# A change to a kernel

A Trainium2 kernel in raw Bass. Each change is traced through the code before it is run; then its result is given, and at the end why.

## The inputs

From the reference program:

~~~python
kernel_name = 'mk_decoder_preln_d1_seqx_r4_0f9587'
~~~

The reference program's inputs, by name, type and shape:

~~~text
x: float32 [4, 512, 512]
ctx_512: float32 [4, 512, 128]
L0_attn_wq_w: float32 [512, 512]
L0_attn_wq_b: float32 [512]
L0_attn_wk_w: float32 [512, 128]
L0_attn_wk_b: float32 [128]
L0_attn_wv_w: float32 [512, 128]
L0_attn_wv_b: float32 [128]
L0_attn_o_w: float32 [512, 512]
L0_attn_o_b: float32 [512]
L0_xattn_W: float32 [1, 256]
L0_xattn_b: float32 [1]
L0_ffn_gate_w: float32 [8, 512]
L0_ffn_w1: float32 [8, 512, 704]
L0_ffn_w2: float32 [8, 352, 512]
L0_ffn_sw1: float32 [352, 512]
L0_ffn_sw2: float32 [352, 512]
L0_ffn_sw3: float32 [512, 352]
~~~

## The kernel

This version passes the check below. Parts that the changes do not touch are left out, as marked.

~~~python
from contextlib import ExitStack
import concourse.bass as bass
from concourse import mybir
F32 = mybir.dt.float32
F16 = mybir.dt.float16
BF16 = mybir.dt.bfloat16
I32 = mybir.dt.int32
U32 = mybir.dt.uint32
ALU = mybir.AluOpType
ACT = mybir.ActivationFunctionType
AX = mybir.AxisListType
B, T, D = 4, 512, 512
P = 128
NT = T // P
KC = D // P
HEADS, KVH, DK = 16, 4, 32
REP = HEADS // KVH
CTX = 128
NE, FF = 8, 352
TOK = B * T
TT = TOK // P
RT = (2 * TOK + NE * (P - 1)) // P
ST = TT // 2
FCH = [(0, 128), (128, 128), (256, 96)]
W1N = KC * 2 * FF
W2N = len(FCH) * D
WN = 2 * (W1N + W2N)
WSCALE = 256.0
EPS = 1e-5
MAGIC = 0x5F3759DF
NEWTON = 13
N_LN = 2 + NEWTON
N_ROPE = 4 * 5
N_AFTER = 2 * N_LN + 2 + NT
SLAB = 3
ARENA = 9552
NPAR = 8
PAIRS = KVH * NT * 2
CHUNK = [4, 0, 1, 2, 3]
PROJ_BANK = [6, 7, 6, 7, 6]
V_BANK = [7, 6]
GROUP_BANK = [4, 6, 4, 6]
OUT_BANK = [5, 7, 5, 7]
ROW_BANK = [0, 2, 6]
XT_BANK = [6, 7, 0, 1]
NQKV = D + 2 * P
def wait_apart(eng, sem, value, carrier):
    eng.wait_ge(sem, value)
    if not isinstance(value, int):
        eng.sem_inc(carrier, 1)
class Chain:
    def __init__(self, eng, sem, base=0):
        self.eng, self.sem, self.base, self.n = eng, sem, base, 0
    def link(self, ins, carrier=None):
        self.n += 1
        ins.then_inc(self.sem, 1)
        if carrier is None:
            self.eng.wait_ge(self.sem, self.base + self.n)
        else:
            wait_apart(self.eng, self.sem, self.base + self.n, carrier)
def decoder_kernel(nc, x, ctx, wq, wk, wv, bqk, bv, wo, bo, wi, wj, b_x, gate, w1, w2, cosT, sinT,
# ... lines 62 to 65 left out
    SC = float(DK) ** -0.5
    with ExitStack() as stack:
        def sb(name, shape, dt):
            return stack.enter_context(nc.sbuf_tensor(name, shape, dt))
        def sem(name):
            return stack.enter_context(nc.semaphore(name))
        W = sb("W", [P, (NE + 1) * WN], F16)
# ... lines 73 to 77 left out
        def take(where, n):
            o = used[where]
            used[where] = o + n
            assert used[where] <= ((NE + 1) * WN // 2 if where == "w" else ARENA), (where, used)
            return (Wf if where == "w" else arena)[:, o:o + n]
        def take16(where, n):
            return take(where, n // 2).bitcast(F16)
# ... lines 85 to 87 left out
        stats2 = take("w", NT * 6).rearrange("p (t s) -> p t s", t=NT)
        mv2 = take("w", NT * 2).rearrange("p (t s) -> p t s", t=NT)
        nw = take("w", 16).rearrange("p (k t) -> p k t", k=4)
        nw2 = take("w", 16).rearrange("p (k t) -> p k t", k=4)
        sib = take("w", 4)
        lnA = take("w", 4)
        lnB = take("w", 4)
        bx_sb = take("w", 2)
        xb = take("w", NT * D).rearrange("p (t d) -> p t d", t=NT)
# ... lines 97 to 106 left out
        sin_sb = take("w", T)
        th = take("w", NT * T).rearrange("p (t m) -> p t m", t=NT)
        wo_stage = th
        Qst = take16("w", HEADS * T).rearrange("p (h t) -> p h t", h=HEADS)
        qk_hi = take16("w", 5 * T).rearrange("p (c t) -> p c t", c=5)
        qk_lo = take16("w", 5 * T).rearrange("p (c t) -> p c t", c=5)
        ctx_sb = take("w", NT * CTX).rearrange("p (t d) -> p t d", t=NT)
        ctxT = take("w", T)
        bo_sb = take("w", D)
        bv_sb = take("w", P)
        wj_sb = take("w", P)
        V = take("w", NT * P).rearrange("p (t d) -> p t d", t=NT)
        ones32 = take("w", DK)
        mk = take("w", P // 2).bitcast(BF16)
        identb = take("w", P // 2).bitcast(BF16)
        m = take("w", NT * HEADS).rearrange("p (t h) -> p t h", t=NT)
        bqk_sb = take("w", 6)
        wi_sb = take("w", 2)
        x2 = take("a", NT * D).rearrange("p (t d) -> p t d", t=NT)
        xr = take("a", NT * D).rearrange("p (t d) -> p t d", t=NT)
        Kst = take16("a", KVH * T).rearrange("p (c t) -> p c t", c=KVH)
        qb = take("a", 2 * T).rearrange("p (s t) -> p s t", s=2)
        t1 = take("a", 2 * T).rearrange("p (s t) -> p s t", s=2)
        sh = take("a", T)
        rot = take("a", T)
        recip = rot
        Vn = sh.rearrange("p (t d) -> p t d", t=NT)
        zero = take("a", D)
        nm_hi = take16("a", T)
        nm_lo = take16("a", T)
        ps = stack.enter_context(nc.psum_tensor("ps", [P, 8, 512], F32))
        consts_ok = sem("consts_ok")
        zero_ok = sem("zero_ok")
        zeroed = sem("zeroed")
# ... lines 141 to 150 left out
        nm_in = sem("nm_in")
        st_out = sem("st_out")
        xn_ok = sem("xn_ok")
        xt_ok = sem("xt_ok")
# ... lines 155 to 183 left out
        x3_ok = sem("x3_ok")
        h3_ok = sem("h3_ok")
# ... lines 186 to 235 left out
        def takeb(n):
            o = ub["o"]
            ub["o"] = o + n
            assert ub["o"] <= ARENA, ub["o"]
            return arena[:, o:o + n]
# ... lines 241 to 259 left out
        LG = lsr[:, 0:TT * NE].rearrange("p (t e) -> p t e", t=TT)
        sidx = lsr[:, TT * NE:2 * TT * NE].bitcast(U32).rearrange("p (t e) -> p t e", t=TT)
        R = lsr[:, 2 * TT * NE:].rearrange("p (t e) -> p t e", t=TT)
        cmt = lsr[:, 0:RT * NE].rearrange("p (i e) -> p i e", i=RT)
        EX = takeb(TT * NE).rearrange("p (t e) -> p t e", t=TT)
# ... lines 265 to 285 left out
        def static(v):
            return isinstance(v, int)
        def w_cols(off, o, n, rows_=P):
            return W[0:rows_, off + o:off + o + n] if static(off) else W[0:rows_, bass.ds(off + o, n)]
        def dram_rows(t_, base, n=P):
            return t_[base:base + n, :] if static(base) else t_[bass.ds(base, n), :]
        def pipeline(eng, base, n, step):
            loops = max(0, (n - 6) // 2) if n > ST else 0
            first = 4 if loops else 0
            for i in range(first):
                step(i, (i + base) % 2, i // 2)
            if loops:
                with eng.Fori(0, loops) as j:
                    step(j * 2 + 4, 0, j + 2)
                    step(j * 2 + 5, 1, j + 2)
            for i in range(first + 2 * loops, n + 2):
                step(i, (i + base) % 2, i // 2)
        def batches(eng, stage_fn):
            stage_fn(0)
            with eng.Fori(1, B - 2) as b:
                stage_fn(b)
            stage_fn(B - 2)
            stage_fn(B - 1)
        def has(b, ahead):
            return not static(b) or 0 <= b + ahead < B
        first_rows = -(-(WN // 2) // D)
        units_at = ((), (0, 1), (2,), (3, 4), (5,), (6, 7), (8,), (9,), (10,), (11,))
        halves = ((0, 0, W1N, 2 * FF), (W1N, 2 * W1N, W2N, D))
        block = stack.enter_context(nc.Block())
        @block.sync
        def _(sp):
            def load_x(b):
                sp.wait_ge(xt_ok, b * NT)
                sp.dma_start(xb, dram_rows(x_rows, b * T, T).rearrange("(t p) d -> p t d", p=P)).then_inc(x_in, 16)
            def load_ctx(b):
                sp.wait_ge(ctxT_ps, b)
                sp.dma_start(ctx_sb, dram_rows(ctx_rows, b * T, T).rearrange("(t p) d -> p t d", p=P))\
                    .then_inc(ctx_ld, 16)
            def load_stacks(b):
                sp.wait_ge(pair_ok, 2 * PAIRS * b)
                sp.wait_ge(rope_ok, 5 * b + 1)
                for c in range(KVH):
                    k_hi, k_lo = qk_hi[32 * c:32 * c + 32, 4, :], qk_lo[32 * c:32 * c + 32, 4, :]
                    for at, src in ((0, k_hi), (32, k_hi), (64, k_lo)):
                        sp.dma_start(Kst[at:at + 32, c, :], src).then_inc(kst_in, 16)
                sp.wait_ge(rope_ok, 5 * b + 5)
                for r in range(REP):
                    q_hi, q_lo = qk_hi[32 * r:32 * r + 32, 0:4, :], qk_lo[32 * r:32 * r + 32, 0:4, :]
                    for at, src in ((0, q_hi), (32, q_lo), (64, q_hi)):
                        sp.dma_start(Qst[at:at + 32, r:HEADS:REP, :], src).then_inc(qst_in, 16)
            def load_negmax(b):
                sp.wait_ge(nmhi_ok, b + 1)
                sp.wait_ge(nmlo_ok, b + 1)
                sp.dma_start(Qst[96:97, :, :], nm_hi[0:HEADS, :]).then_inc(nm_in, 16)
                sp.dma_start(Qst[97:98, :, :], nm_lo[0:HEADS, :]).then_inc(nm_in, 16)
            def load_xr(b):
                sp.wait_ge(st_out, 16 * 2 * NT * b)
                sp.dma_start(xr, dram_rows(x_rows, b * T, T).rearrange("(t p) d -> p t d", p=P)).then_inc(xr_in, 16)
            def store_rows(b):
                for t in range(NT):
                    sp.wait_ge(x3_ok, NT * b + t + 1)
                    sp.dma_start(dram_rows(x3d, b * T + t * P), x2[:, t, :]).then_inc(st_out, 16)
                for t in range(NT):
                    sp.wait_ge(h3_ok, NT * b + t + 1)
                    sp.dma_start(dram_rows(h3d, b * T + t * P), xr[:, t, :]).then_inc(st_out, 16)
            load_x(0)
            for lo, n, src in ((0, D, wq), (D, P, wk), (D + P, P, wv)):
                sp.dma_start(wstage[:, :, lo:lo + n], src.rearrange("(k p) n -> p k n", p=P)).then_inc(wqkv_in, 16)
            for dst, src in ((bqk_sb[:, 0:5], bqk), (cos_sb, cosT), (sin_sb, sinT), (bv_sb, bv), (wj_sb, wj),
                             (wi_sb[:, 0:1], wi), (bx_sb[:, 0:1], b_x), (bo_sb, bo)):
                sp.dma_start(dst, src).then_inc(par_in, 16)
            sp.dma_start(wo_stage, wo.rearrange("(k p) n -> p k n", p=P)).then_inc(wo_in, 16)
            load_ctx(0)
            load_x(1)
            load_stacks(0)
            sp.wait_ge(zero_ok, 1)
            with sp.Fori(0, RT) as i:
                sp.dma_start(disp[bass.ds(i * P, P), :], zero).then_inc(zeroed, 16)
            def batch(b):
                load_negmax(b)
                if has(b, 2):
                    load_x(b + 2)
                if has(b, -1):
                    store_rows(b - 1)
                load_xr(b)
                if has(b, 1):
                    load_stacks(b + 1)
                    load_ctx(b + 1)
            batches(sp, batch)
            sp.wait_ge(sj_ps, B)
            sp.wait_ge(xrb_ok, NT * B)
            sp.dma_start(g_f, gate.rearrange("(k p) e -> p k e", p=P)).then_inc(g_in, 16)
            def load_rows(b):
                sp.dma_start(rows16[:, b * NT:(b + 1) * NT, :],
                             h3d[b * T:(b + 1) * T, :].rearrange("(t p) d -> p t d", p=P)).then_inc(row_in[b], 16)
            for b in range(B - 1):
                load_rows(b)
            store_rows(B - 1)
            sp.wait_ge(zeroed, 16 * RT)
            sp.wait_ge(st_out, 16 * 2 * NT * B)
            def tiles(base, n, mode):
                fb = base - TT
                first = 0 if mode == "shared" else ST
                src, src0 = (disp, 0) if mode == "routed" else (h3d, first * P)
                dst, dst0 = {"shared": (xsd, 0), "routed": (yd, 0), "final": (out_rows, first * P)}[mode]
                def load(i, slot, src=src, src0=src0):
                    if not (static(i) and i + fb < 2):
                        sp.wait_ge(bt_ps, i + (base - 1))
                    sp.dma_start(bx[:, slot, :], dram_rows(src, i * P + src0)).then_inc(b_in[slot], 16)
                def step(i, k, h):
                    if not static(i) or i + 2 < n:
                        load(i + 2, k)
                    elif mode == "routed" and i < n:
                        load(i + 2, k, h3d, (ST - n) * P)
                    if not static(i) or i >= 2:
                        sp.wait_ge(y_ok, i + (fb - 1))
                        sp.dma_start(dram_rows(dst, i * P + (dst0 - 2 * P)), yb[:, k, :]).then_inc(y_out[k], 16)
                        if mode == "final":
                            sp.wait_ge(fin_ok, i - 1)
                            sp.dma_start(out_rows[(i - 2) * P:(i - 1) * P, :], fin[:, i % 2, :])\
                                .then_inc(fin_out[i % 2], 16)
                    if mode != "routed" and i < n:
                        sp.dma_start(x3b[:, i % 2, :], x3d[(first + i) * P:(first + i + 1) * P, :])\
                            .then_inc(x3_in[i % 2], 16)
                    if mode == "final" and i < n:
                        sp.dma_start(xs[:, i % 2, :], xsd[i * P:(i + 1) * P, :]).then_inc(xs_in[i % 2], 16)
                    if mode == "shared":
                        for u in units_at[i]:
                            load_half(2 + u)
                def load_half(u):
                    if u < 2 * (NE + 1 - SLAB):
                        sp.wait_ge(wlo_ok, 2 * SLAB + u - 1)
                        s, half = SLAB + u // 2, u % 2
                        o, _, cols, r = halves[half]
                        sp.dma_start(stage[:, o:o + cols].rearrange("p (k n) -> p k n", n=r),
                                     (w1, w2)[half][s].rearrange("(k p) n -> p k n", p=P)).then_inc(stage_sp[half], 16)
                if mode != "final":
                    for i in range(2):
                        load(i, (i + base) % 2)
                if mode == "shared":
                    load_rows(B - 1)
                pipeline(sp, base, n, step)
# ... lines 428 to 438 left out
        def _(pool):
# ... lines 440 to 450 left out
            def rope_cos(b):
                for k in range(5):
                    pool.wait_ge(qb_ok, 5 * b + k + 1)
                    pool.wait_ge(rope_ok, 5 * b + max(0, k - 1))
                    pool.tensor_tensor(t1[:, k % 2, :], qb[:, k % 2, :], cos_sb, ALU.mult).then_inc(t1_ok, 1)
            def add_bias(b):
                pool.wait_ge(xr_in, 16 * b + 16)
                for t in range(NT):
                    pool.tensor_tensor(xr[:, t, :], xr[:, t, :], bo_sb, ALU.add).then_inc(xrb_ok, 1)
            def select(b):
                for u in range(PAIRS):
                    wait_apart(pool, p_ok, PAIRS * b + u + 1, pool_waits)
                    blk = pT[:, u % 4, :, 0:P]
                    pool.affine_select(out=blk, in_=blk, compare_op=ALU.is_ge, fill=0.0, base=0,
                                       pattern=[[0, 2], [1, P]], channel_multiplier=-1).then_inc(mask_ok, 1)
            def load_half(s, h):
                src = (w1, w2)[h]
                src = src[s:s + 1] if static(s) else src[bass.ds(s, 1)]
                o, _, n, r = halves[h]
                pool.dma_start(stage[:, o:o + n].rearrange("p (k n) -> p k n", n=r),
                               src.rearrange("o (k p) n -> p (o k) n", p=P)).then_inc(stage_in[h], 16)
            def low_parts(s):
                for h, (o, dst, n, _) in enumerate(halves):
                    pool.wait_ge(wst_ok, s * 2 + (h + 1))
                    pool.tensor_tensor(w_cols(s * WN, dst + n, n), stage[:, o:o + n], w_cols(s * WN, dst, n),
                                       ALU.subtract).then_inc(wlo_ok, 1)
                    pool.wait_ge(wlo_ok, s * 2 + (h + 1))
                    load_half(s + 1, h)
# ... lines 479 to 484 left out
            def batch(b):
                if has(b, 1):
                    rope_cos(b + 1)
                select(b)
                add_bias(b)
                if has(b, 1):
                    low_parts(b)
            batches(pool, batch)
            pool.wait_ge(st_out, 16 * 2 * NT * B)
            pool.memset(lt_b, 1.0).then_inc(pz, 1)
            pool.memset(on_b, 1.0).then_inc(bconst, 1)
# ... lines 496 to 525 left out
        def _(a):
            def project(b):
# ... lines 528 to 534 left out
                for k in range(5):
                    a.wait_ge(proj_ok, 7 * b + k + 1)
                    a.wait_ge(rope_ok, 5 * b + max(0, k - 1))
                    a.activation(qb[:, k % 2, :], ps[:, PROJ_BANK[k], :], ACT.Identity,
                                 bias=bqk_sb[:, CHUNK[k]:CHUNK[k] + 1], scale=1.0 / WSCALE).then_inc(qb_ok, 1)
            def context(b):
                a.wait_ge(ctxT_ps, b + 1)
                a.activation(ctxT, ps[:, 4, :], ACT.Copy).then_inc(ctxT_ok, 1)
                a.wait_ge(sj_ps, b + 1)
                a.wait_ge(sib_ok, b + 1)
                a.wait_ge(x3_ok, NT * b)
                if static(b) and b == 0:
                    a.wait_ge(wo_ok, 1)
                for t in range(NT):
                    a.activation(th[:, t, :], ps[:, 4, :], ACT.Tanh, bias=sib[:, t:t + 1], scale=0.5).then_inc(th_ok, 1)
            def negmax(b):
                a.wait_ge(mt_ps, b + 1)
                a.wait_ge(nm_in, 32 * b)
                a.activation(nm_hi[0:HEADS, :], ps[0:HEADS, 5, :], ACT.Copy, scale=-1.0).then_inc(nmhi_ok, 1)
            def exps(b):
                for u in range(PAIRS):
                    n = T - P * (u // 2 % NT)
                    a.wait_ge(pair_ok, PAIRS * (2 * b + 1) + u + 1) if static(b) else \
                        a.wait_ge(pair_ok, b * (2 * PAIRS) + (PAIRS + u + 1))
                    if not static(b) or PAIRS * b + u >= 4:
                        if static(b) or u >= 4:
                            a.wait_ge(pv_ok, PAIRS * b + (u - 3))
                        else:
                            a.wait_ge(pv_ok, PAIRS * b)
                    a.activation(pT[:, u % 4, :, 0:n], ps[:, 2 * (u % 2):2 * (u % 2) + 2, 0:n], ACT.Exp, scale=SC)\
                        .then_inc(p_ok, 1)
            def high_part(s, half):
                o, dst, n, _ = halves[half]
                if static(s) and s > SLAB:
                    a.wait_ge(stage_sp[half], (s - SLAB) * 16)
                    if s >= NE - 1:
                        a.wait_ge(sc_out[0], 32 * first_rows)
                    if s == NE:
                        a.wait_ge(sc_out[1], 32 * (TT - first_rows))
                else:
                    a.wait_ge(stage_in[half], s * 16 + 16)
                a.activation(w_cols(s * WN, dst, n), stage[:, o:o + n], ACT.Copy, scale=WSCALE).then_inc(whi_ok, 1)
            def scale_stage(s, half):
                st = stage[:, halves[half][0]:halves[half][0] + halves[half][2]]
                a.wait_ge(whi_ok, s * 2 + (half + 1))
                a.activation(st, st, ACT.Copy, scale=WSCALE).then_inc(wst_ok, 1)
            a.wait_ge(wqkv_in, 48)
            a.activation(wqkv_hi[:, :, 0:D], wstage[:, :, 0:D], ACT.Copy, scale=WSCALE)
            a.activation(wqkv_hi[:, :, D:NQKV], wstage[:, :, D:NQKV], ACT.Copy, scale=WSCALE).then_inc(wqkv_hi_ok, 1)
            project(0)
            def copy_values(b):
                a.wait_ge(v_ok, 2 * b + 2)
                a.wait_ge(pv_ok, PAIRS * b)
                a.activation(V, Vn, ACT.Copy).then_inc(vc_ok, 1)
            copy_values(0)
            a.wait_ge(wo_in, 16)
            a.activation(wo_hi, wo_stage, ACT.Copy, scale=WSCALE).then_inc(wo_hi_ok, 1)
            def batch(b):
                negmax(b)
                if has(b, 1):
                    project(b + 1)
                exps(b)
                context(b)
                if has(b, 1):
                    copy_values(b + 1)
                    for half in range(2):
                        high_part(b, half)
                        scale_stage(b, half)
            batches(a, batch)
            def router():
                def step(i, k):
                    a.wait_ge(bt_ps, i + 1)
                    if not static(i) or i >= 2:
                        a.wait_ge(lg_ps, i - 1)
                    a.activation(bhi[:, k, :, :], ps[:, 6 * k, :].rearrange("p (k t) -> p k t", k=KC), ACT.Copy)\
                        .then_inc(bhi_ok, 1)
                step(0, 0)
                step(1, 1)
                with a.Fori(1, TT // 2) as j:
                    step(j * 2, 0)
                    step(j * 2 + 1, 1)
            def tiles(base, n, mode):
                fb = base - TT
                def hi_part(i, k):
                    a.wait_ge(bt_ps, i + (base + 1))
                    if static(i) and i + fb < 2:
                        a.wait_ge(lg_ps, TT)
                    else:
                        a.wait_ge(up_ps, i + (fb - 1))
                    a.activation(bhi[:, k, :, :], ps[:, 0, :].rearrange("p (k t) -> p k t", k=KC), ACT.Copy)\
                        .then_inc(bhi_ok, 1)
                def step(i, k, h):
                    if not static(i) or i < n:
                        a.wait_ge(up_ps, i + (fb + 1))
                        if not static(i) or i + fb >= 2:
                            a.wait_ge(act_ok, i + (fb - 1))
                        a.activation(sil[:, k, :], ps[:, 1 + 2 * k, 0:FF], ACT.Silu, scale=1.0 / WSCALE)\
                            .then_inc(silu_ok, 1)
                    if not static(i) or i + 1 < n:
                        hi_part(i + 1, 1 - k)
                    if not static(i) or 1 <= i <= n:
                        a.wait_ge(at_ps, i + fb)
                        if not static(i) or i + fb >= 3:
                            a.wait_ge(dn_ps, i + (fb - 2))
                        a.activation(ahi[:, 1 - k, :, :], ps[:, 5, 0:3 * P].rearrange("p (k t) -> p k t", k=3), ACT.Copy)\
                            .then_inc(ahi_ok, 1)
                    if mode == "routed" and (not static(i) or i >= 2):
                        a.wait_ge(dn_ps, i + (fb - 1))
                        a.wait_ge(y_out[k], h * 16 + (fb // 2 - 1) * 16)
                        a.activation(yb[:, k, :], ps[:, 6, :], ACT.Copy, scale=1.0 / WSCALE).then_inc(y_ok, 1)
                    if mode == "shared":
                        if i == 0:
                            a.wait_ge(diff_ok, 1)
                            a.activation(EX, EX, ACT.Exp).then_inc(e_ok, 1)
                        for u in units_at[i]:
                            high_part(SLAB + u // 2, u % 2)
                hi_part(0, base % 2)
                pipeline(a, base, n, step)
            router()
            a.wait_ge(st_out, 16 * 2 * NT * B)
            tiles(TT, ST, "shared")
            tiles(TT + ST, RT, "routed")
            tiles(TT + ST + RT, ST, "final")
        @block.vector
        def _(v):
            def newton(ch, mv_, nw_):
                var, half, tmp, y = (nw_[:, i, :] for i in range(4))
                ch.link(v.tensor_scalar(var, mv_[:, :, 1], EPS, None, ALU.add))
                ch.link(v.tensor_scalar(tmp.bitcast(I32), var.bitcast(I32), 1, None, ALU.arith_shift_right))
                ch.link(v.tensor_scalar(half, var, -0.5, None, ALU.mult))
                ch.link(v.tensor_scalar(y.bitcast(I32), tmp.bitcast(I32), -1, MAGIC, ALU.mult, ALU.add))
                for _ in range(3):
                    ch.link(v.tensor_tensor(tmp, y, y, ALU.mult))
                    ch.link(v.tensor_tensor(tmp, tmp, half, ALU.mult))
                    ch.link(v.scalar_tensor_tensor(out=y, in0=tmp, scalar=1.5, in1=y, op0=ALU.add, op1=ALU.mult))
            def norm_stats(ch, src, st, mv_):
                for t in range(NT):
                    ins = v.bn_stats(st[:, t, :], src[:, t, :])
                ch.link(ins, v_waits)
                for t in range(NT):
                    ins = v.bn_aggr(mv_[:, t, :], st[:, t, :])
                ch.link(ins)
            def x_chain(b):
                return Chain(v, ch_ln, b * N_LN)
            def x_stats(b, ch):
                v.wait_ge(x_in, 16 * b + 16)
                norm_stats(ch, xb, stats, mv)
            def x_divide():
                for t in range(NT):
                    v.tensor_scalar(xb[:, t, :], xb[:, t, :], mv[:, t, 0:1], nw[:, 3, t:t + 1], ALU.subtract,
                                    ALU.mult).then_inc(xn_ok, 1)
            def norm_x(b):
                ch = x_chain(b)
                x_stats(b, ch)
                newton(ch, mv, nw)
                x_divide()
            def low_parts_of_rows(b):
                for t in range(NT):
                    v.wait_ge(xhi_ok, NT * b + t + 1)
                    v.tensor_tensor(xlo[:, :, t * P:(t + 1) * P],
                                    ps[:, XT_BANK[t], :].rearrange("p (k t) -> p k t", k=KC),
                                    xhi[:, :, t * P:(t + 1) * P], ALU.subtract).then_inc(xlo_ok, 1)
            def rotate(b):
                ch = Chain(v, ch_rope, b * N_ROPE)
# ... lines 699 to 701 left out
                for k in range(6):
# ... lines 703 to 705 left out
                    if k >= 1:
                        c = CHUNK[k - 1]
                        v.tensor_tensor(qk_lo[:, c, :], rot, qk_hi[:, c, :], ALU.subtract).then_inc(rope_ok, 1)
                    if k < 5:
                        ch.link(exchange)
# ... lines 711 to 717 left out
            def values(b):
                for half in range(2):
                    v.wait_ge(proj_ok, 7 * b + 6 + half)
                    for i in range(2):
                        ins = v.scalar_tensor_tensor(out=Vn[:, 2 * half + i, :],
                                                     in0=ps[:, V_BANK[half], i * P:(i + 1) * P], scalar=1.0 / WSCALE,
                                                     in1=bv_sb, op0=ALU.mult, op1=ALU.add)
                    ins.then_inc(v_ok, 1)
            def maxima(b):
                for u in range(PAIRS):
                    t, hp = u // (HEADS // 2), u % (HEADS // 2)
                    v.wait_ge(pair_ok, b * (2 * PAIRS) + (u + 1))
                    if u == 0:
                        v.wait_ge(mt_ps, b)
                    bank = ROW_BANK[u % 3]
                    v.tensor_reduce(m[:, t, 2 * hp:2 * hp + 2], ps[:, bank:bank + 2, 0:P * (t + 1)],
                                    AX.X, ALU.max).then_inc(m_ok, 1)
                v.wait_ge(nmhi_ok, b + 1)
                v.scalar_tensor_tensor(out=nm_lo[0:HEADS, :], in0=ps[0:HEADS, 5, :], scalar=-1.0,
                                       in1=nm_hi[0:HEADS, :], op0=ALU.mult, op1=ALU.subtract).then_inc(nmlo_ok, 1)
            def normalise(b, c):
                v.wait_ge(pv_ok, PAIRS * b + (8 * c + 8))
                v.wait_ge(oTp_ok, KVH * b + c)
                rc0 = 2 * c + 1
                v.reciprocal(recip, ps[:, GROUP_BANK[c] + 1, :]).then_inc(rc_ok, 1)
                v.wait_ge(rc_ok, b * (2 * KVH) + rc0)
                v.tensor_tensor(recip, ps[:, GROUP_BANK[c], :], recip, ALU.mult).then_inc(oT_ok, 1)
                v.wait_ge(oT_ok, KVH * b + (c + 1))
                v.tensor_copy(oT_hi[:, c, :], recip).then_inc(rc_ok, 1)
                v.wait_ge(rc_ok, b * (2 * KVH) + (rc0 + 1))
                v.tensor_tensor(oT_lo[:, c, :], recip, oT_hi[:, c, :], ALU.subtract).then_inc(oTp_ok, 1)
            def context(b):
                v.wait_ge(si_ps, b + 1)
                v.wait_ge(th_ok, NT * b)
                v.tensor_scalar(sib, ps[:, 5, 0:NT], bx_sb[:, 0:1], 0.5, ALU.add, ALU.mult).then_inc(sib_ok, 1)
            def add_output(b, t):
                if t == 0:
                    v.wait_ge(st_out, 16 * 2 * NT * b)
                v.wait_ge(op_ps, NT * b + (t + 1))
                v.wait_ge(xrb_ok, NT * b + (t + 1))
                v.scalar_tensor_tensor(out=x2[:, t, :], in0=ps[:, OUT_BANK[t], :], scalar=1.0 / WSCALE,
                                       in1=xr[:, t, :], op0=ALU.mult, op1=ALU.add).then_inc(x2_ok, 1)
            def after_chain(b):
                return Chain(v, ch_op, b * N_AFTER)
            def x2_stats(b, ch):
                v.wait_ge(x2_ok, NT * b + NT)
                norm_stats(ch, x2, stats2, mv2)
                newton(ch, mv2, nw2)
                ch.link(v.tensor_tensor(lnB, mv2[:, :, 0], nw2[:, 3, :], ALU.mult))
                v.tensor_scalar(lnA, nw2[:, 3, :], 0.4, 1.0, ALU.mult, ALU.add)
                ch.link(v.tensor_scalar(lnB, lnB, -0.4, 0.3, ALU.mult, ALU.add))
            def form_x3(b, ch):
                v.wait_ge(th_ok, NT * b + NT)
                for t in range(NT):
                    ch.link(v.tensor_scalar(x2[:, t, :], x2[:, t, :], lnA[:, t:t + 1], lnB[:, t:t + 1], ALU.mult,
                                            ALU.add))
                    v.scalar_tensor_tensor(out=x2[:, t, :], in0=th[:, t, :], scalar=0.3, in1=x2[:, t, :],
                                           op0=ALU.mult, op1=ALU.add).then_inc(x3_ok, 1)
            def x3_stats(b, ch):
                v.wait_ge(x3_ok, NT * b + NT)
                norm_stats(ch, x2, stats2, mv2)
                newton(ch, mv2, nw2)
            def form_h3(b, ch):
                for t in range(NT):
                    v.tensor_scalar(xr[:, t, :], x2[:, t, :], mv2[:, t, 0:1], nw2[:, 3, t:t + 1], ALU.subtract,
                                    ALU.mult).then_inc(h3_ok, 1)
                assert ch.n == N_AFTER, ch.n
            def low_part(s, half):
                o, dst, n, _ = halves[half]
                v.wait_ge(whi_ok, s * 2 + (half + 1))
                v.scalar_tensor_tensor(out=w_cols(s * WN, dst + n, n), in0=stage[:, o:o + n], scalar=WSCALE,
                                       in1=w_cols(s * WN, dst, n), op0=ALU.mult, op1=ALU.subtract).then_inc(wlo_ok, 1)
            v.memset(Kst[96:98, :, :], 1.0).then_inc(kones_ok, 1)
            norm_x(0)
            low_parts_of_rows(0)
            v.wait_ge(wqkv_hi_ok, 1)
            v.scalar_tensor_tensor(out=wqkv_lo.rearrange("p k n -> p (k n)"), in0=stage[:, 0:KC * NQKV], scalar=WSCALE,
                                   in1=wqkv_hi.rearrange("p k n -> p (k n)"), op0=ALU.mult,
                                   op1=ALU.subtract).then_inc(wqkv_ok, 1)
            v.wait_ge(par_in, 16 * NPAR)
            rotate(0)
            values(0)
            norm_x(1)
            v.wait_ge(wo_hi_ok, 1)
            v.scalar_tensor_tensor(out=wo_lo, in0=wo_stage, scalar=WSCALE, in1=wo_hi, op0=ALU.mult,
                                   op1=ALU.subtract).then_inc(wo_ok, 1)
            def batch(b):
                maxima(b)
                if has(b, 1):
                    low_parts_of_rows(b + 1)
                    rotate(b + 1)
                    values(b + 1)
                ch = after_chain(b - 1) if has(b, -1) else None
                if ch:
                    x2_stats(b - 1, ch)
                normalise(b, 0)
                if ch:
                    form_x3(b - 1, ch)
                normalise(b, 1)
                if ch:
                    x3_stats(b - 1, ch)
                    form_h3(b - 1, ch)
                normalise(b, 2)
                normalise(b, 3)
                context(b)
                add_output(b, 0)
                if has(b, 2):
                    xch = x_chain(b + 2)
                    x_stats(b + 2, xch)
                add_output(b, 1)
                if has(b, 2):
                    newton(xch, mv, nw)
                add_output(b, 2)
                if has(b, 2):
                    x_divide()
                add_output(b, 3)
            batches(v, batch)
            rch = Chain(v, r_dve)
            v.wait_ge(g_in, 16)
            rch.link(v.tensor_scalar(g_f, g_f, WSCALE, None, ALU.mult))
            v.memset(ps[96:P, 5, 2 * P:3 * P], 0.0).then_inc(g_ok, 1)
            rch.link(v.tensor_copy(g_hi, g_f))
            v.tensor_tensor(g_lo, g_f, g_hi, ALU.subtract).then_inc(g_ok, 1)
            def route_tiles(first, last):
                def lo_part(i, k):
                    v.wait_ge(bhi_ok, i + 1)
                    v.tensor_tensor(blo[:, k, :, :], ps[:, 6 * k, :].rearrange("p (k t) -> p k t", k=KC), bhi[:, k, :, :],
                                    ALU.subtract).then_inc(blo_ok, 1)
                def take_logits(i, k):
                    v.wait_ge(lg_ps, i + 1)
                    v.tensor_scalar(LG[:, i, :], ps[:, 7 - 2 * k, 0:NE], 1.0 / WSCALE, None, ALU.mult).then_inc(lg_ok, 1)
                for i in range(first, last):
                    lo_part(i, i % 2)
# ... lines 851 to 859 left out
            route_tiles(2 * NT, 3 * NT)
            x3_stats(B - 1, ch)
            form_h3(B - 1, ch)
            route_tiles(3 * NT, TT)
            def best_two():
# ... lines 865 to 871 left out
                rch.link(ins)
                v.tensor_tensor(EX, srt, srt[:, :, 0:1].to_broadcast([P, TT, NE]), ALU.subtract).then_inc(diff_ok, 1)
                for c in range(2):
                    rch.link(v.tensor_copy(idx_f[:, c, :], sidx[:, :, c]))
# ... lines 876 to 880 left out
            def count_pairs():
                v.wait_ge(cnt_ps, 1)
                tot = ps[:, 7, TT * NE:2 * TT * NE].rearrange("p (t e) -> p t e", t=TT)
                rch.link(v.memset(pre[:, 0, :], 0.0))
                for t in range(1, TT):
                    rch.link(v.tensor_tensor(pre[:, t, :], tot[:, t - 1, :], pre[:, t - 1, :], ALU.add))
                rch.link(v.tensor_tensor(nte[:, 0, :], tot[:, TT - 1, :], pre[:, TT - 1, :], ALU.add))
                rch.link(v.tensor_tensor(cmp, it128, nte[:, 0, :].unsqueeze(2).to_broadcast([P, NE, 16]), ALU.is_lt))
                rch.link(v.tensor_reduce(nte[:, 1, :], cmp, AX.X, ALU.add))
                rch.link(v.tensor_copy(nte[:, 2, 0:1], nte[:, 1, 0:1]))
                for e in range(1, NE):
                    rch.link(v.tensor_tensor(nte[:, 2, e:e + 1], nte[:, 2, e - 1:e], nte[:, 1, e:e + 1], ALU.add))
# ... lines 893 to 905 left out
            def weigh_pairs():
                v.wait_ge(e_ok, 1)
                rch.link(v.tensor_reduce(zs[:, 0, :], EX, AX.X, ALU.add))
                rch.link(v.reciprocal(zs[:, 1, :], zs[:, 0, :]))
                for c in range(2):
                    rch.link(v.tensor_tensor(zs[:, 2 + c, :], EX[:, :, c], zs[:, 1, :], ALU.mult))
                rch.link(v.scalar_tensor_tensor(out=zs[:, 0, :], in0=zs[:, 2, :], scalar=1e-20, in1=zs[:, 3, :],
                                                op0=ALU.add, op1=ALU.add))
                rch.link(v.reciprocal(zs[:, 1, :], zs[:, 0, :]))
                for c in range(2):
                    rch.link(v.tensor_tensor(w12[:, c, :], zs[:, 2 + c, :], zs[:, 1, :], ALU.mult))
            def tiles(base, n, mode):
                fb = base - TT
                def lo_part(i, k):
                    v.wait_ge(bhi_ok, i + (base + 1))
                    v.tensor_tensor(blo[:, k, :, :], ps[:, 0, :].rearrange("p (k t) -> p k t", k=KC), bhi[:, k, :, :],
                                    ALU.subtract).then_inc(blo_ok, 1)
                def add_rows(acc, rows, t, k):
                    nonlocal added
                    for c in range(2):
                        ins = v.scalar_tensor_tensor(out=acc, in0=rows[:, k, c, :], scalar=w12[:, c, t:t + 1], in1=acc,
                                                     op0=ALU.mult, op1=ALU.add)
                        if c == 0:
                            added += 1
                            ins.then_inc(fch, 1)
                            v.wait_ge(fch, added)
                    return ins
                added = 0
                def step(i, k, h):
# ... lines 935 to 942 left out
                    if not static(i) or 1 <= i <= n:
                        v.wait_ge(ahi_ok, i + fb)
                        v.tensor_tensor(alo[:, 1 - k, :, :], ps[:, 5, 0:3 * P].rearrange("p (k t) -> p k t", k=3),
                                        ahi[:, 1 - k, :, :], ALU.subtract).then_inc(alo_ok, 1)
                    if mode == "final" and i >= 2:
                        s, seen = i % 2, i // 2
# ... lines 949 to 959 left out
                    if mode != "routed" and i >= 2:
                        s, seen = i % 2, i // 2
                        v.wait_ge(dn_ps, i + (fb - 1))
                        v.wait_ge(x3_in[s], 16 * seen + (16 * (ST // 2) if mode == "final" else 0))
                        if i + fb >= 4:
                            v.wait_ge(y_out[k], 16 * ((i - 2 + fb) // 2))
# ... lines 966 to 978 left out
                pipeline(v, base, n, step)
            v.wait_ge(st_out, 16 * 2 * NT * B)
            tiles(TT, ST, "shared")
            tiles(TT + ST, RT, "routed")
            tiles(TT + ST + RT, ST, "final")
        @block.tensor
        def _(pe):
            def project(b):
# ... lines 987 to 1012 left out
                for half in range(2):
# ... lines 1014 to 1021 left out
                    ins.then_inc(proj_ok, 1)
            def context(b):
                pe.wait_ge(ctx_ld, 16 * b + 16)
                pe.wait_ge(oT_ok, KVH * b + 3)
                for t in range(NT):
                    ins = pe.transpose(ps[:, 4, t * P:(t + 1) * P], ctx_sb[:, t, :], ident[:, :])
                ins.then_inc(ctxT_ps, 1)
                pe.wait_ge(ctxT_ok, b + 1)
                for t in range(NT):
                    ins = pe.matmul(ps[:, 5, t:t + 1], ctxT[:, t * P:(t + 1) * P], wi_sb[:, 0:1], start=True, stop=True)
                ins.then_inc(si_ps, 1)
                pe.matmul(ps[:, 4, :], wj_sb, ctxT, start=True, stop=True).then_inc(sj_ps, 1)
# ... lines 1034 to 1058 left out
            def attend(b):
                LAG = 2
# ... lines 1061 to 1113 left out
            def batch(b):
                row_scores(b)
                if has(b, 1):
                    project(b + 1)
                attend(b)
                context(b)
                output(b)
            batches(pe, batch)
            def router():
                def transpose_rows(i, k):
                    own = i >= (B - 1) * NT
                    if own:
                        pe.wait_ge(h3_ok, i + 1)
                    else:
                        pe.wait_ge(row_in[i // NT], 16)
                    if i >= 2:
                        pe.wait_ge(blo_ok, i - 1)
                    for c in range(KC):
                        row = (xr[:, i % NT, :] if own else rows16[:, i, :])[:, c * P:(c + 1) * P]
                        ins = pe.transpose(ps[:, 6 * k, c * P:(c + 1) * P], row, ident[:, :])
                    ins.then_inc(bt_ps, 1)
                def logits(i, k):
                    pe.wait_ge(blo_ok, i + 1)
                    if i >= 2:
                        pe.wait_ge(lg_ok, i - 1)
                    n = 0
                    for left, g in ((bhi, g_hi), (bhi, g_lo), (blo, g_hi)):
                        for c in range(KC):
                            ins = pe.matmul(ps[:, 7 - 2 * k, 0:NE], left[:, k, c, :], g[:, c, :], start=(n == 0),
                                            stop=(n == 3 * KC - 1))
                            n += 1
                    ins.then_inc(lg_ps, 1)
# ... lines 1146 to 1150 left out
            def tiles(base, n, mode):
                fb = base - TT
                def transpose_rows(i, k, h):
                    pe.wait_ge(b_in[k], 16 * ((i + fb) // 2 + 1) if static(i) else h * 16 + (fb // 2 + 1) * 16)
                    pe.wait_ge(blo_ok, i + base)
                    for c in range(KC):
                        ins = pe.transpose(ps[:, 0, c * P:(c + 1) * P], bx[:, k, c * P:(c + 1) * P], ident[:, :])
                    ins.then_inc(bt_ps, 1)
                def expert_of(i):
                    if mode != "routed":
                        return 0
                    at = toff[0:1, i:i + 1] if static(i) else toff[0:1, bass.ds(i, 1)]
                    return pe.value_load(at, min_val=WN, max_val=NE * WN)
                def up(i, k):
                    off = expert_of(i)
                    pe.wait_ge(blo_ok, i + (base + 1))
                    if not static(i) or i + fb >= 2:
                        pe.wait_ge(act_ok, i + (fb - 1))
                    n = 0
                    for left, part in ((bhi, 0), (bhi, 1), (blo, 0)):
                        for c in range(KC):
                            for g in range(2):
                                ins = pe.matmul(ps[:, 1 + 2 * k + g, 0:FF], left[:, k, c, :],
                                                w_cols(off, part * W1N + c * 2 * FF + g * FF, FF),
                                                start=(n == 0), stop=(n == 3 * KC - 1))
                            n += 1
                    ins.then_inc(up_ps, 1)
                def down(i, k):
                    off = expert_of(i)
                    pe.wait_ge(alo_ok, i + (fb + 1))
                    pe.wait_ge(y_ok, i + fb) if not static(i) or i + fb >= 1 else None
                    n = 0
                    for left, part in ((ahi, 0), (ahi, 1), (alo, 0)):
                        for c, (_, r) in enumerate(FCH):
                            ins = pe.matmul(ps[:, 6, :], left[0:r, k, c, :],
                                            w_cols(off, 2 * W1N + part * W2N + c * D, D, r), start=(n == 0), stop=(n == 8))
                            n += 1
                    ins.then_inc(dn_ps, 1)
                def step(i, k, h):
                    if not static(i) or i < n:
                        up(i, k)
                    if not static(i) or i + 1 < n:
                        transpose_rows(i + 1, 1 - k, h + i % 2 if static(i) else h + k)
                    if not static(i) or 1 <= i <= n:
                        pe.wait_ge(act_ok, i + fb)
                        if not static(i) or i + fb >= 2:
                            pe.wait_ge(alo_ok, i + (fb - 1))
                        for c, (o, r) in enumerate(FCH):
                            ins = pe.transpose(ps[0:r, 5, c * P:(c + 1) * P], act[:, 1 - k, o:o + r], ident[:, :])
                        ins.then_inc(at_ps, 1)
                    if not static(i) or i >= 2:
                        down(i - 2, k)
                transpose_rows(0, base % 2, 0)
                if mode == "shared":
                    pe.wait_ge(mb_ok, 1)
                    pe.wait_ge(lg_ok, TT)
                    pe.matmul(ps[:, 7, 0:TT * NE], lt_b, Mb, start=True, stop=True)
                    pe.matmul(ps[:, 7, TT * NE:2 * TT * NE], on_b, Mb, start=True, stop=True).then_inc(cnt_ps, 1)
                pipeline(pe, base, n, step)
# ... lines 1210 to 1219 left out
def rope_tables():
    import numpy as np
    half = DK // 2
    inv = (1.0 / 10000.0 ** (np.arange(half, dtype=np.float32) / np.float32(half))).astype(np.float32)
    ang = np.arange(T, dtype=np.float32)[None, :] * inv[:, None]
    cos, sin = np.cos(ang).astype(np.float32), np.sin(ang).astype(np.float32)
    return (np.ascontiguousarray(np.tile(np.concatenate([cos, cos]), (P // DK, 1))),
            np.ascontiguousarray(np.tile(np.concatenate([-sin, sin]), (P // DK, 1))))
def kernel(**inputs):
# ... lines 1229 to 1249 left out
    for name, a in ins.items():
        a = np.ascontiguousarray(a)
        arrays["in_" + name] = a
        aps[name] = nc.dram_tensor("in_" + name, a.shape, mb.dt.float32, kind="ExternalInput").ap()
    aps["out"] = nc.dram_tensor("out_0", (B, T, D), mb.dt.float32, kind="ExternalOutput").ap()
    for name, n in (("h3d", TOK), ("xsd", TOK), ("x3d", TOK), ("disp", RT * P), ("yd", RT * P)):
        aps[name] = nc.dram_tensor(name, (n, D), mb.dt.float32).ap()
# ... lines 1257 to 1260 left out
~~~

## The check

Each version is built for the chip and then run in the instruction-level simulator with its race detector on. The run must end, and the outputs must be finite and agree with the reference within bounds. A version can fail by a data race, a semaphore race, a deadlock, NaN or inf, wrong values, a read of memory that it has not written, or a refusal by the build. The simulator fills memory that was never written with NaN and refuses most reads of bytes that still belong to an earlier tile.

## Change 1, to the kernel above

~~~diff
--- before.py
+++ after.py
@@ -122,7 +122,7 @@
         m = take("w", NT * HEADS).rearrange("p (t h) -> p t h", t=NT)
         bqk_sb = take("w", 6)
         wi_sb = take("w", 2)
-        x2 = take("a", NT * D).rearrange("p (t d) -> p t d", t=NT)
+        x3s = take("a", NT * D).rearrange("p (t d) -> p t d", t=NT)
         xr = take("a", NT * D).rearrange("p (t d) -> p t d", t=NT)
         Kst = take16("a", KVH * T).rearrange("p (c t) -> p c t", c=KVH)
         qb = take("a", 2 * T).rearrange("p (s t) -> p s t", s=2)
@@ -311,6 +311,8 @@
         first_rows = -(-(WN // 2) // D)
         units_at = ((), (0, 1), (2,), (3, 4), (5,), (6, 7), (8,), (9,), (10,), (11,))
         halves = ((0, 0, W1N, 2 * FF), (W1N, 2 * W1N, W2N, D))
+        def h3_place(b):
+            return xr if static(b) and b == B - 1 else x3s
         block = stack.enter_context(nc.Block())
         @block.sync
         def _(sp):
@@ -339,15 +341,16 @@
                 sp.dma_start(Qst[96:97, :, :], nm_hi[0:HEADS, :]).then_inc(nm_in, 16)
                 sp.dma_start(Qst[97:98, :, :], nm_lo[0:HEADS, :]).then_inc(nm_in, 16)
             def load_xr(b):
-                sp.wait_ge(st_out, 16 * 2 * NT * b)
+                sp.wait_ge(x3_ok, NT * b)
                 sp.dma_start(xr, dram_rows(x_rows, b * T, T).rearrange("(t p) d -> p t d", p=P)).then_inc(xr_in, 16)
-            def store_rows(b):
+            def store_x3(b):
                 for t in range(NT):
                     sp.wait_ge(x3_ok, NT * b + t + 1)
-                    sp.dma_start(dram_rows(x3d, b * T + t * P), x2[:, t, :]).then_inc(st_out, 16)
+                    sp.dma_start(dram_rows(x3d, b * T + t * P), x3s[:, t, :]).then_inc(st_out, 16)
+            def store_h3(b):
                 for t in range(NT):
                     sp.wait_ge(h3_ok, NT * b + t + 1)
-                    sp.dma_start(dram_rows(h3d, b * T + t * P), xr[:, t, :]).then_inc(st_out, 16)
+                    sp.dma_start(dram_rows(h3d, b * T + t * P), h3_place(b)[:, t, :]).then_inc(st_out, 16)
             load_x(0)
             for lo, n, src in ((0, D, wq), (D, P, wk), (D + P, P, wv)):
                 sp.dma_start(wstage[:, :, lo:lo + n], src.rearrange("(k p) n -> p k n", p=P)).then_inc(wqkv_in, 16)
@@ -366,11 +369,13 @@
                 if has(b, 2):
                     load_x(b + 2)
                 if has(b, -1):
-                    store_rows(b - 1)
+                    store_x3(b - 1)
                 load_xr(b)
                 if has(b, 1):
                     load_stacks(b + 1)
                     load_ctx(b + 1)
+                if has(b, -1):
+                    store_h3(b - 1)
             batches(sp, batch)
             sp.wait_ge(sj_ps, B)
             sp.wait_ge(xrb_ok, NT * B)
@@ -378,9 +383,11 @@
             def load_rows(b):
                 sp.dma_start(rows16[:, b * NT:(b + 1) * NT, :],
                              h3d[b * T:(b + 1) * T, :].rearrange("(t p) d -> p t d", p=P)).then_inc(row_in[b], 16)
+            sp.wait_ge(st_out, 16 * 2 * NT * (B - 1))
             for b in range(B - 1):
                 load_rows(b)
-            store_rows(B - 1)
+            store_x3(B - 1)
+            store_h3(B - 1)
             sp.wait_ge(zeroed, 16 * RT)
             sp.wait_ge(st_out, 16 * 2 * NT * B)
             def tiles(base, n, mode):
@@ -751,35 +758,36 @@
                 v.wait_ge(th_ok, NT * b)
                 v.tensor_scalar(sib, ps[:, 5, 0:NT], bx_sb[:, 0:1], 0.5, ALU.add, ALU.mult).then_inc(sib_ok, 1)
             def add_output(b, t):
-                if t == 0:
-                    v.wait_ge(st_out, 16 * 2 * NT * b)
                 v.wait_ge(op_ps, NT * b + (t + 1))
                 v.wait_ge(xrb_ok, NT * b + (t + 1))
-                v.scalar_tensor_tensor(out=x2[:, t, :], in0=ps[:, OUT_BANK[t], :], scalar=1.0 / WSCALE,
+                v.scalar_tensor_tensor(out=xr[:, t, :], in0=ps[:, OUT_BANK[t], :], scalar=1.0 / WSCALE,
                                        in1=xr[:, t, :], op0=ALU.mult, op1=ALU.add).then_inc(x2_ok, 1)
             def after_chain(b):
                 return Chain(v, ch_op, b * N_AFTER)
             def x2_stats(b, ch):
                 v.wait_ge(x2_ok, NT * b + NT)
-                norm_stats(ch, x2, stats2, mv2)
+                norm_stats(ch, xr, stats2, mv2)
                 newton(ch, mv2, nw2)
                 ch.link(v.tensor_tensor(lnB, mv2[:, :, 0], nw2[:, 3, :], ALU.mult))
                 v.tensor_scalar(lnA, nw2[:, 3, :], 0.4, 1.0, ALU.mult, ALU.add)
                 ch.link(v.tensor_scalar(lnB, lnB, -0.4, 0.3, ALU.mult, ALU.add))
             def form_x3(b, ch):
                 v.wait_ge(th_ok, NT * b + NT)
-                for t in range(NT):
-                    ch.link(v.tensor_scalar(x2[:, t, :], x2[:, t, :], lnA[:, t:t + 1], lnB[:, t:t + 1], ALU.mult,
+                v.wait_ge(st_out, 16 * 2 * NT * b)
+                for t in range(NT):
+                    ch.link(v.tensor_scalar(x3s[:, t, :], xr[:, t, :], lnA[:, t:t + 1], lnB[:, t:t + 1], ALU.mult,
                                             ALU.add))
-                    v.scalar_tensor_tensor(out=x2[:, t, :], in0=th[:, t, :], scalar=0.3, in1=x2[:, t, :],
+                    v.scalar_tensor_tensor(out=x3s[:, t, :], in0=th[:, t, :], scalar=0.3, in1=x3s[:, t, :],
                                            op0=ALU.mult, op1=ALU.add).then_inc(x3_ok, 1)
             def x3_stats(b, ch):
                 v.wait_ge(x3_ok, NT * b + NT)
-                norm_stats(ch, x2, stats2, mv2)
+                norm_stats(ch, x3s, stats2, mv2)
                 newton(ch, mv2, nw2)
             def form_h3(b, ch):
-                for t in range(NT):
-                    v.tensor_scalar(xr[:, t, :], x2[:, t, :], mv2[:, t, 0:1], nw2[:, 3, t:t + 1], ALU.subtract,
+                if h3_place(b) is x3s:
+                    v.wait_ge(st_out, b * (16 * 2 * NT) + 16 * NT)
+                for t in range(NT):
+                    v.tensor_scalar(h3_place(b)[:, t, :], x3s[:, t, :], mv2[:, t, 0:1], nw2[:, 3, t:t + 1], ALU.subtract,
                                     ALU.mult).then_inc(h3_ok, 1)
                 assert ch.n == N_AFTER, ch.n
             def low_part(s, half):
@@ -814,19 +822,20 @@
                 if ch:
                     form_x3(b - 1, ch)
                 normalise(b, 1)
-                if ch:
-                    x3_stats(b - 1, ch)
-                    form_h3(b - 1, ch)
                 normalise(b, 2)
-                normalise(b, 3)
-                context(b)
-                add_output(b, 0)
                 if has(b, 2):
                     xch = x_chain(b + 2)
                     x_stats(b + 2, xch)
-                add_output(b, 1)
+                normalise(b, 3)
+                context(b)
                 if has(b, 2):
                     newton(xch, mv, nw)
+                add_output(b, 0)
+                if ch:
+                    x3_stats(b - 1, ch)
+                add_output(b, 1)
+                if ch:
+                    form_h3(b - 1, ch)
                 add_output(b, 2)
                 if has(b, 2):
                     x_divide()
~~~

### Trace

1. The diff, hunk by hunk.
   - The SBUF slot `x2` (NT*D columns of the arena) becomes `x3s`, same size and offset.
   - `h3_place(b)` is new: `xr` for static b == B-1, else `x3s`.
   - `load_xr(b)` waits `x3_ok` NT*b instead of `st_out`.
   - `store_rows` splits into `store_x3` (from `x3s`) and `store_h3` (from `h3_place`); in the SP batch `store_h3(b-1)` moves to the end.
   - The tail gains `sp.wait_ge(st_out, 16 * 2 * NT * (B - 1))` before `load_rows`.
   - `add_output` writes `xr` in place and loses its `st_out` wait.
   - `x2_stats` reads `xr`; `form_x3` reads `xr`, writes `x3s` and gains an `st_out` wait; `form_h3` writes `h3_place(b)` after a new `st_out` wait.
   - The vector batch is reordered: `x_stats(b+2)` after `normalise(b, 2)`, its `newton` after `context`, `x3_stats(b-1)` after `add_output(b, 0)`, `form_h3(b-1)` after `add_output(b, 1)`.

2. Trips. With B = 4, `batches` runs b = 0 static, one `Fori` trip b = 1, then 2 and 3 static. `h3_place` therefore sees b-1 = 0, 1, 2, all giving `x3s`; only the tail's `form_h3(B - 1, ch)` sees static 3 and takes `xr`. SP's `store_h3` picks the same places, and the router reads own rows from `xr[:, i % NT, :]` after `h3_ok`, matching the last batch.

3. Can `load_xr(b)` overwrite x2 still being read? Readers of x2(b-1) in `xr` are `x2_stats(b-1)` and the first instruction of each tile in `form_x3(b-1)`. The former is linked by `ch_op`; the latter is linked before the instruction that raises `x3_ok`. At b = 1 SP waits for `x3_ok` >= 4, at b = 3 for 12, each the last tile's increment, so every reader has finished. After the last `load_xr(3)`, h3(3) goes into `xr` only after `x3_stats(3)` has waited for `x3_ok` 16. No overlap.

4. Does `add_output` need the removed wait? It protected `x2` against pending stores. The new destination `xr[:, t, :]` was filled by the load, and the bias add raises `xrb_ok`, waited at NT*b+t+1. No store reads `xr` before batch 3's h3 stores. Operands: one PSUM input and one SBUF input with an fp32 SBUF output, the earlier form.

5. Can `form_x3(b)` overwrite h3(b-1) before it is stored? It waits `st_out` 128*b. At b = 1 (vector batch 2) that is 128: four x3 and four h3 stores of batch 0, 16 each. Could x3 stores of batch 1 fill the count early? They wait for `x3_ok` 5 and more, which only this `form_x3` raises. At most 128 can have been issued, so the value means all landed.

6. Can `form_h3(b)` overwrite x3 still being stored? It waits 128*b+64. For b = 0: 64; for b = 2: 320. The h3 stores that could add further counts wait for `h3_ok` raised by this very function, so all issued increments are needed. `x3_stats` reads precede it on the queue and are linked. For b = 3 the destination is `xr`, so no wait is needed.

7. Is there a cycle through the moved `store_h3`? SP batch b ends waiting for `h3_ok` 4*b. Vector reaches `form_h3(b-1)` after `add_output(b, 1)`, needing `op_ps` 4b+2 and `xrb_ok` 4b+2.
   - The first follows PE `context(b)`, which needs `ctx_ld` 16b+16, issued in SP batch b-1 (or the prologue for 0).
   - The second needs `load_xr(b)`, issued earlier in SP batch b after `x3_ok` 4b. `form_x3(b-1)` raises that after `normalise(b, 0)`, with `th_ok` from ACT's previous batch and `st_out` from SP's previous batch.
   - `load_stacks(b+1)` lies before `store_h3(b-1)` and needs `rope_ok` from `rotate(b + 1)`, earlier in the vector batch, plus `pair_ok` 2*PAIRS*(b+1) from the PE.
   - `load_ctx(b+1)` needs `ctxT_ps` b+1, after `normalise(b, 2)`.

   The bodies of `attend` and `output` are partly left out, but none of these printed edges points back at `store_h3`.

8. Does the earlier `x_stats(b + 2)` stall `normalise(b, 3)` for ever? It needs `x_in` from `load_x(b+2)`, the step right after `load_negmax(b)` on SP. That load needs `xt_ok` 4(b+2), from the PE's `project(b + 1)`, before `attend(b)`; `load_negmax` needs `nmlo_ok` from `maxima(b)`. Both come earlier than `normalise(b, 2)`, so the wait ends.

9. Scratch under the new order. `xb`/`mv`/`nw` belong to `x_chain`, `stats2`/`mv2`/`nw2` to the after chain. `newton(xch, mv, nw)` now runs between uses of the second set without touching it, and `x_divide` comes before any new `x_stats`. `mv2` and `nw2` from `x3_stats` are read by `form_h3` two tiles later, with only `add_output` between. The next `x2_stats` waits `x2_ok` NT*b+NT, raised by instructions queued after `form_h3`. The Trainium skill warns that same-engine read-after-write on the Vector engine needs a semaphore; every statistic's last producer is linked before its reader. The two chains use separate semaphores, and link counts per batch are unchanged, so the N_AFTER assertion holds.

10. `th`: ACT `context(b)` waits `x3_ok` NT*b before rewriting it, and `form_x3(b-1)` raises that in vector batch b after reading `th`. Position unchanged.

11. Tail: previously `load_xr(3)` had waited `st_out` 384, which ordered `load_rows(0..2)` after the h3 stores. That wait left, and the new 384 replaces it: all stores of batches 0 to 2 are already issued by then, and `store_x3(3)` comes later, so the count is exact and attainable. `load_rows(B - 1)` still follows 512. The unseen lines 851 to 859 carry batch 3's calls; nothing printed shows them using the old name.

12. Builder shape: runs of two or three waits before one vector instruction existed in the old `add_output`; the new places have no longer runs. `bn_aggr` keeps its carrier. Space is unchanged.

13. Weighing: the riskiest new access is h3 written in place over `x3s` while x3 is being stored, closed by `v.wait_ge(st_out, b * (16 * 2 * NT) + 16 * NT)`; the next riskiest is the early reload of `xr`, closed by `sp.wait_ge(x3_ok, NT * b)`. No fault was found on the printed lines; the forecast is a pass, with residual doubt over omitted lines.

Verdict before the run: it passes the check (chance of passing: 86 in 100).

### Result

The version passed the check.

## Why change 1 passed

A near version failed with a data race:

~~~text
RaceCondition: Single-core race (core 0)
READ(h3d) without proper synchronization with prior op WRITE(h3d) that updates st_out to 336, but this READ only waited on st_out >= 320. Both are SDMA packets (numbered per (queue, engine) ring, over the whole run, in the order their producers registered them): prior is packets on HWDGE queue of SP (qSPDynamicHW) engines 0,1,2,3,4,5,6,7,8,9,10,11,12,13,14,15 (#187 on engine 0); current is packets on HWDGE queue of SP (qSPDynamicHW) engines 0,1,2,3,4,5,6,7,8,9,10,11,12,13,14,15 (#194 on engine 0): same ring (engine 0), but no packet from #187 up to (not including) #194 carries DMB, and a bit o [cut]
[cut]
~~~

From that version to this one:

~~~diff
--- before.py
+++ after.py
@@ -384,4 +384,5 @@
                 sp.dma_start(rows16[:, b * NT:(b + 1) * NT, :],
                              h3d[b * T:(b + 1) * T, :].rearrange("(t p) d -> p t d", p=P)).then_inc(row_in[b], 16)
+            sp.wait_ge(st_out, 16 * 2 * NT * (B - 1))
             for b in range(B - 1):
                 load_rows(b)
@@ -822,18 +823,18 @@
                     form_x3(b - 1, ch)
                 normalise(b, 1)
-                if ch:
-                    x3_stats(b - 1, ch)
                 normalise(b, 2)
-                normalise(b, 3)
-                context(b)
-                if ch:
-                    form_h3(b - 1, ch)
-                add_output(b, 0)
                 if has(b, 2):
                     xch = x_chain(b + 2)
                     x_stats(b + 2, xch)
-                add_output(b, 1)
+                normalise(b, 3)
+                context(b)
                 if has(b, 2):
                     newton(xch, mv, nw)
+                add_output(b, 0)
+                if ch:
+                    x3_stats(b - 1, ch)
+                add_output(b, 1)
+                if ch:
+                    form_h3(b - 1, ch)
                 add_output(b, 2)
                 if has(b, 2):
~~~

The place most easily broken is the DRAM read-back of `h3d`. Before the change, `load_xr(3)` waited `st_out` for 16*2*4*3 = 384, which also put every store of batches 0 to 2 before `load_rows`. The change weakens that wait to `x3_ok`. SP then learns at most 320, through `form_h3(2)` (2*128+64) and `h3_ok`. The four h3 stores of batch 2, which carry `st_out` to 336, 352, 368 and 384, follow, and nothing on SP waits for them to land before `load_rows`.

The near version lacks `sp.wait_ge(st_out, 16 * 2 * NT * (B - 1))`. Its vector batch is also ordered differently, but that reordering adds or removes no `st_out` wait. Its message names a READ of `h3d` that waited only for 320 against a WRITE that takes `st_out` to 336: the first h3 store of batch 2. The reader is likely `load_rows(2)`: four stores, the gate load and three row loads run from #187 to #194, one packet each.

Both sit on one SP queue. The deciding rule is from the Trainium skill: sharing a queue or engine does not order a DMA that reads what an earlier DMA wrote after that write, so the reader must wait for the writer's full semaphore count. The message applies the same rule. The added line waits for 384, a value that stores issued by then reach exactly.

In the other buffers, x3 and h3 share `x3s` under the 128*b and 128*b+64 waits, and `xr` reloads after `x3_ok`.

On a chip. No chip run of this version is shown, and a pass in the simulator leaves that open.

The trace in hindsight. Step 11 decided it: it found that the wait of 384 had left `load_xr(3)` and that the new line replaces it, which the near run confirms.

One side remark is loose and one is false. Step 12 says "`bn_aggr` keeps its carrier"; the carrier is an argument of the `bn_stats` link, `ch.link(ins, v_waits)`, and the wait it carries stands before `bn_aggr`, so the remark holds in substance. Step 9 says `form_h3` reads the statistics "two tiles later"; one `add_output`, tile 1, lies between.

Steps 7 and 8 rested partly on left-out bodies (`attend`, `output`, `project`), and step 11 on unseen lines 851 to 859. The pass settles, for the simulator, the doubts about a cycle and about the old name `x2`.

To carry over. When a change weakens or moves a DMA wait that guarded an SBUF buffer, list what else that count ordered, above all later DRAM read-backs of the stored rows; for a read-back, sharing a queue does not replace the wait.
